# A change to a kernel

A Trainium2 kernel in raw Bass. Each change is traced through the code before it is run; then its result is given, and at the end why.

## The inputs

From the reference program:

~~~python
kernel_name = 'mk_decoder_postln_d2_seqx_r4_0cd960'
~~~

The reference program's inputs, by name, type and shape:

~~~text
x: float32 [8, 256, 512]
ctx_2048: float32 [8, 256, 512]
mask_Bx1x2048_fk1: float32 [8, 1, 512]
L0_attn_q_out: float32 [512, 512]
L0_attn_k_out: float32 [512, 512]
L0_attn_v_out: float32 [512, 512]
L0_attn_w_out: float32 [512, 512]
L0_xattn_Wq: float32 [256, 256]
L0_xattn_bq: float32 [256]
L0_xattn_Wk: float32 [256, 256]
L0_xattn_bk: float32 [256]
L0_xattn_Wv: float32 [256, 256]
L0_xattn_bv: float32 [256]
L0_ffn_W_router: float32 [512, 8]
L0_ffn_W_gate: float32 [512, 1376]
L0_ffn_W_up: float32 [512, 1376]
L0_ffn_W_down: float32 [1376, 512]
L0_ffn_sA_gate: float32 [512, 8]
L0_ffn_sB_gate: float32 [8, 1376]
L0_ffn_sA_up: float32 [512, 8]
L0_ffn_sB_up: float32 [8, 1376]
L0_ffn_sA_down: float32 [1376, 8]
L0_ffn_sB_down: float32 [8, 512]
L0_ffn_A_gate: float32 [8, 512, 8]
L0_ffn_B_gate: float32 [8, 8, 1376]
L0_ffn_A_up: float32 [8, 512, 8]
L0_ffn_B_up: float32 [8, 8, 1376]
L0_ffn_A_down: float32 [8, 1376, 8]
L0_ffn_B_down: float32 [8, 8, 512]
L0_ffn_expert_bias: float32 [8]
L1_attn_W_dq: float32 [512, 128]
L1_attn_W_uq: float32 [128, 512]
L1_attn_q_ln_g: float32 [128]
L1_attn_q_ln_b: float32 [128]
L1_attn_W_dkv: float32 [512, 128]
L1_attn_W_ukv: float32 [128, 1024]
L1_attn_kv_ln_g: float32 [128]
L1_attn_kv_ln_b: float32 [128]
L1_attn_W_o: float32 [512, 512]
L1_xattn_Wq: float32 [512, 2048]
L1_xattn_Wk: float32 [512, 512]
L1_xattn_Wv: float32 [512, 512]
L1_xattn_Wo: float32 [2048, 512]
L1_xattn_q_norm_w: float32 [128]
L1_xattn_k_norm_w: float32 [128]
L1_ffn_router_w: float32 [512, 8]
L1_ffn_gate_w: float32 [8, 512, 512]
L1_ffn_up_w: float32 [8, 512, 512]
L1_ffn_down_w: float32 [8, 512, 512]
L1_ffn_shared_gate_w: float32 [512, 512]
L1_ffn_shared_up_w: float32 [512, 512]
L1_ffn_shared_down_w: float32 [512, 512]
~~~

## The kernel

This version passes the check below. Parts that the changes do not touch are left out, as marked.

~~~python
from contextlib import ExitStack
import concourse.bass as bass
from concourse import mybir
F32 = mybir.dt.float32
BF16 = mybir.dt.bfloat16
F32R = mybir.dt.float32r
ALU = mybir.AluOpType
ACT = mybir.ActivationFunctionType
AX = mybir.AxisListType
P = 128
B = 8
T = 256
D = 512
KC = D // P
TT = T // P
TURNS = B // 2
H = 16
DH = D // H
# ... lines 19 to 21 left out
    def __init__(self, base, turn, turns, first=0):
        self.base, self.per, self.at, self.first = base, [0] * 8, {}, first
        for use, bank in turn:
            self.at[use] = (bank, self.per[bank])
            self.per[bank] += 1
        self.after = [n + turns * per for n, per in zip(base, self.per)]
    def bank(self, use):
        return self.at[use][0]
    def before(self, use, turn):
        bank, nth = self.at[use]
        return turn * self.per[bank] + (self.base[bank] + nth - self.first * self.per[bank])
class Segments:
# ... lines 34 to 37 left out
        self.after, self.now = self.last.after, self.loop
    def bank(self, use):
        return self.now.bank(use)
    def before(self, use, turn):
        return self.now.before(use, turn)
    def walk(self, engine, front, sequence):
# ... lines 44 to 46 left out
        with engine.Fori(0, TURNS - 1) as turn:
            sequence(turn, 0, (turn, 1, turn))
            sequence(turn, 1, (turn, 0, turn + 1))
        self.now = self.last
        sequence(TURNS - 1, 0, (TURNS - 1, 1, TURNS - 1))
        sequence(TURNS - 1, 1, None)
# ... lines 53 to 58 stand in the diff
    pairs = [(0, 0), (0, 1), (1, 0)]
    for k, (a, b) in enumerate(pairs):
        ins = pe.matmul(out, stationary[a].bitcast(F32R), moving[b].bitcast(F32R), start=start and k == 0,
                        stop=stop and k == len(pairs) - 1, **more)
    return ins
class Core:
    def __init__(self, nc, ctx):
        self.nc, self.ctx = nc, ctx
        self.banks = ctx.enter_context(nc.psum_tensor("banks", [P, 8, 512], F32))
        self.psum = [self.banks[:, i, :] for i in range(8)]
        self.bank_full = [ctx.enter_context(nc.semaphore(f"bank_full{i}")) for i in range(8)]
        self.bank_free = [ctx.enter_context(nc.semaphore(f"bank_free{i}")) for i in range(8)]
        self.uses = [0] * 8
        self.held, self.held_ctx = [], ctx.enter_context(ExitStack())
        self.ident = ctx.enter_context(nc.sbuf_tensor("ident", [P, P], F32))
        self.ident_bf = ctx.enter_context(nc.sbuf_tensor("ident_bf", [P, P], BF16))
        self.causal = ctx.enter_context(nc.sbuf_tensor("causal", [P, 4, P], BF16))
        self.minus_half = ctx.enter_context(nc.sbuf_tensor("minus_half", [P, 32], F32))
    def semaphore(self, name):
        self.held.append(self.held_ctx.enter_context(self.nc.semaphore(name)))
# ... lines 79 to 87 left out
def constants(core):
    nc = core.nc
    with ExitStack() as ctx:
# ... lines 91 to 93 left out
        def _(pool):
            for bank in range(8):
                pool.sem_inc(core.bank_free[bank], 1)
            pool.memset(core.ident[:, :], 0.0).then_inc(filled, 1)
            pool.memset(core.ident_bf[:, :], 0.0).then_inc(filled, 1)
            pool.memset(core.causal[:, :, :], 0.0).then_inc(filled, 1)
            pool.memset(core.minus_half[:, :], -0.5).then_inc(filled, 1)
            pool.wait_ge(filled, 4)
            pool.affine_select(out=core.ident[:, :], in_=core.ident[:, :], compare_op=ALU.not_equal, fill=1.0,
                               base=0, pattern=[[-1, P]], channel_multiplier=1).then_inc(filled, 1)
            pool.affine_select(out=core.ident_bf[:, :], in_=core.ident_bf[:, :], compare_op=ALU.not_equal,
# ... lines 105 to 109 left out
class Norm:
    def __init__(self, core, name):
# ... lines 112 to 118 left out
        self.loaded = [core.semaphore(f"{name}_x_loaded{u}") for u in range(2)]
# ... lines 120 to 124 left out
def norm_dve(core, norm, uses, turn, u):
    dve = core.nc.vector
    full, free = core.bank_full, core.bank_free
# ... lines 128 to 132 left out
    dve.wait_ge(norm.loaded[u], turn * 16 + 16)
# ... lines 134 to 151 left out
    for j in range(TT):
        dve.wait_ge(norm.rstd_ready, turn * 2 + (u + 1))
        dve.tensor_scalar(z[:, j, :], z[:, j, :], norm.moments[:, j, 0:1], norm.rstd[:, j:j + 1],
                          ALU.subtract, ALU.mult).then_inc(norm.out_ready, 1)
def norm_pool(core, norm, turn, u, steps=Norm.STEPS):
# ... lines 157 to 160 left out
def load_x(core, norm, x_src, b, u):
    core.nc.sync.dma_start(norm.x[:, u], x_src[b].rearrange("(j p) d -> p j d", p=P)).then_inc(norm.loaded[u], 16)
# ... lines 163 to 165 left out
def rows_in_and_out(core, norm, uses, x_src, x_dst, load_context=None, context_free=None):
    sp = core.nc.sync
    def x_free(turn, u):
        bank, n = uses.bank(f"y1.{u}"), uses.before(f"y1.{u}", turn)
# ... lines 170 to 181 left out
            load_x(core, norm, x_src, turn * 2 + (u + 2), u)
            store_x(core, norm, x_dst, turn * 2 + u, turn, u)
    for u in range(2):
# ... lines 185 to 193 stand in the diff
    def front_uses(u):
# ... lines 195 to 213 stand in the diff
    full, free, psum = core.bank_full, core.bank_free, core.psum
    with ExitStack() as ctx:
        core.ctx_stage = ctx
        def sb(tag, shape, dtype=F32):
            return ctx.enter_context(nc.sbuf_tensor(f"{name}_{tag}", shape, dtype))
        def sem(tag):
            return core.semaphore(f"{name}_{tag}")
        norm = Norm(core, name)
        if latent:
# ... lines 223 to 231 left out
            low = sb("low", [P, 4, RANK])
            lowT = sb("lowT", [P, 4, P])
            low_steps = sem("low_steps")
            low_rstd_ready = sem("low_rstd_ready")
        else:
            w_q = sb("w_q", [P, KC, D])
            w_k = sb("w_k", [P, KC, D])
            w_v = sb("w_v", [P, KC, D])
            x_high = sb("x_high", [P, KC, T])
            x_rest = sb("x_rest", [P, KC, T])
            x_steps = sem("x_steps")
# ... lines 243 to 277 stand in the diff
        def wait_full(engine, use, turn):
            engine.wait_ge(full[uses.bank(use)], uses.before(use, turn) + 1)
        def wait_free(engine, use, turn):
# ... lines 281 to 287 stand in the diff
            rows_in_and_out(core, norm, uses, x_src, x_dst)
        @block.gpsimd
        def _(pool):
            if latent:
                pool.dma_start(w_down[:, :, 0:RANK], weights["dq"].rearrange("(c p) n -> p c n", p=P)).then_inc(weights_loaded, 16)
                pool.dma_start(w_down[:, :, RANK:], weights["dkv"].rearrange("(c p) n -> p c n", p=P)).then_inc(weights_loaded, 16)
                pool.dma_start(w_uq[:, :], weights["uq"]).then_inc(weights_loaded, 16)
                pool.dma_start(w_ukv[:, :], weights["ukv"]).then_inc(weights_loaded, 16)
                for j, key in enumerate(("q_g", "kv_g")):
# ... lines 297 to 303 stand in the diff
            def front(turn, u, own):
                if latent:
# ... lines 306 to 319 stand in the diff
                    use = f"xT{j}.{u}"
                    wait_full(act, use, turn)
                    act.copy(xT[:, 2 * j:2 * j + 2, :], psum[uses.bank(use)][:, :].rearrange("p (c t) -> p c t", c=2))\
                        .then_inc(free[uses.bank(use)], 1)
            def take_lowT(turn, u, own):
                use = f"lowT.{u}"
                wait_full(act, use, turn)
                act.wait_ge(weights_loaded, 16 * SMALL)
                for j in range(2):
                    ins = act.activation(lowT[:, 2 * j:2 * j + 2, :],
                                         psum[uses.bank(use)][:, 2 * j * P:(2 * j + 2) * P].rearrange("p (c t) -> p c t", c=2),
                                         ACT.Identity, bias=beta[:, j:j + 1], scale=gamma[:, j:j + 1])
                ins.then_inc(free[uses.bank(use)], 1)
            def front(turn, u, own):
                take_xT(turn, u, own)
                if latent:
                    take_lowT(turn, u, own)
            def sequence(turn, u, following):
                b = turn * 2 + u
                for j in range(2):
                    use = f"q{j}.{u}"
                    wait_full(act, use, turn)
                    act.activation(qT[:, 2 * j:2 * j + 2, :], psum[uses.bank(use)][:, :].rearrange("p (c t) -> p c t", c=2),
                                   ACT.Copy, scale=float(DH) ** -0.5).then_inc(free[uses.bank(use)], 1)
                for j in range(TT):
# ... lines 345 to 374 stand in the diff
                    take_lowT(*following)
            uses.walk(act, front, sequence)
        @block.vector
        def _(dve):
            for key in whole_w:
                dve.wait_ge(loaded[key], 16)
                high_part(dve, high_w[key][:, :, :], whole_w[key][:, :, :]).then_inc(rounded, 1)
                if key in ("q", "k"):
                    split_weight(dve, key)
            def front(turn, u, own):
                b = own * 2 + u
                if not latent:
                    for j in range(2):
                        wait_free(dve, f"xT{j}.{u}", turn)
                    high_part(dve, x_high[:, :, :], xT[:, :, :]).then_inc(x_steps, 1)
                    dve.wait_ge(x_steps, b * 2 + 1)
                    subtract(dve, x_rest[:, :, :], xT[:, :, :], x_high[:, :, :]).then_inc(x_steps, 1)
                    return
                use = f"low.{u}"
# ... lines 394 to 408 left out
                for part in range(4):
                    j, t = part // 2, part % 2
                    ins = dve.tensor_scalar(low[:, part, :], bank[:, (2 * t + j) * P:(2 * t + j + 1) * P],
                                            low_moments[:, part, 0:1], low_rstd[:, part:part + 1],
                                            ALU.subtract, ALU.mult)
# ... lines 414 to 477 stand in the diff
            uses.walk(dve, front, sequence)
        @block.tensor
        def _(pe):
            if latent:
                pe.wait_ge(weights_loaded, 16 * SMALL)
            def done(ins, use):
                ins.then_inc(full[uses.bank(use)], 1)
            def wait_split(key):
                pe.wait_ge(*split_of(key))
            def transpose_x(turn, u, own):
                pe.wait_ge(norm.loaded[u], own * 16 + 16)
                for j in range(2):
                    use = f"xT{j}.{u}"
                    wait_bank(pe, use, turn)
                    for c in range(2):
                        for t in range(TT):
                            d = 2 * j + c
                            ins = pe.transpose(psum[uses.bank(use)][:, (c * TT + t) * P:(c * TT + t + 1) * P],
                                               norm.x[:, u, t, d * P:(d + 1) * P], core.ident[:, :])
                    done(ins, use)
            def low_product(turn, u, own):
                for j in range(2):
                    wait_free(pe, f"xT{j}.{u}", turn)
                use = f"low.{u}"
# ... lines 502 to 506 left out
                done(ins, use)
            def transpose_low(turn, u, own):
                use = f"low.{u}"
                wait_free(pe, use, turn)
                use = f"lowT.{u}"
                wait_bank(pe, use, turn)
                for part in range(4):
                    ins = pe.transpose(psum[uses.bank(use)][:, part * P:(part + 1) * P], low[:, part, :], core.ident[:, :])
                done(ins, use)
            def front(turn, u, own):
                transpose_x(turn, u, own)
                if latent:
                    low_product(turn, u, own)
                    transpose_low(turn, u, own)
# ... lines 521 to 527 stand in the diff
                    for j in range(2):
                        use = f"{key}{j}.{u}"
                        wait_bank(pe, use, turn)
                        for m in range(2):
                            cols = slice((2 * j + m) * P, (2 * j + m + 1) * P)
                            out = psum[uses.bank(use)][:, m * T:(m + 1) * T]
                            if latent:
                                w, low_x = (w_uq, lowT[:, 0:2, :]) if key == "q" else (w_ukv, lowT[:, 2:4, :])
# ... lines 536 to 543 left out
                        done(ins, use)
                for t in range(TT):
                    use = f"v{t}.{u}"
                    wait_bank(pe, use, turn)
                    if latent:
                        ins = pe.matmul(psum[uses.bank(use)][:, :], lowT[:, 2 + t, :], w_ukv[:, D:2 * D], start=True, stop=True)
                    else:
                        wait_split("v")
                        for c in range(KC):
# ... lines 553 to 610 stand in the diff
                    low_product(*following)
# ... lines 612 to 630 stand in the diff
                if latent and following:
                    transpose_low(*following)
            uses.walk(pe, front, sequence)
SIZE = T
CH = SIZE // H
POS = D
PT = POS // P
# ... lines 638 to 658 left out
def xattn_schedule(has_next, only_lead=False):
    steps = []
    def add(step):
        primed = step[0].endswith("'") or step[0].startswith("project")
        if has_next if primed else not only_lead:
            steps.append(step)
# ... lines 665 to 670 left out
        for kind, at in (("maxima", MAXIMA_AT), ("shift", SHIFT_AT)):
# ... lines 672 to 690 left out
def cross_attention_masked(core, name, x_src, ctx_src, x_dst, mask, mask_cols, onehot, weights):
# ... lines 692 to 712 left out
    before = BankUses(core.uses, listed("a", first_steps, ring), 1)
    looped = BankUses(before.after, listed("0", middle, ring) + listed("1", middle, ring), TURNS - 1)
    ending = BankUses(looped.after, listed("0", middle, ring) + listed("1", last, ring), 1)
    core.uses = ending.after
    full, free, psum = core.bank_full, core.bank_free, core.psum
    with ExitStack() as ctx:
        core.ctx_stage = ctx
        def sb(tag, shape, dtype=F32):
            return ctx.enter_context(nc.sbuf_tensor(f"{name}_{tag}", shape, dtype))
        def sem(tag):
            return core.semaphore(f"{name}_{tag}")
        norm = Norm(core, name)
        context = sb("context", [P, 2, TT, POS])
# ... lines 726 to 731 left out
        w_q = sb("w_q", [P, TT, SIZE])
        w_k = sb("w_k", [P, TT, SIZE])
        w_v = sb("w_v", [P, TT, SIZE])
# ... lines 735 to 743 left out
        minus_max = sb("minus_max", [P, 2, 4, PT])
# ... lines 745 to 747 left out
        probs = sb("probs", [P, 8, POS])
        heads_out = sb("heads_out", [P, 2, POS])
        inverse = sb("inverse", [P, POS])
# ... lines 751 to 772 left out
        class At:
            def __init__(self, uses, tag, turn, b, u):
                self.uses, self.tag, self.turn, self.b, self.u = uses, tag, turn, b, u
            def bank(self, use):
                return self.uses.bank(self.tag + use)
            def wait_bank(self, engine, use):
                engine.wait_ge(free[self.bank(use)], self.uses.before(self.tag + use, self.turn) + 1)
            def wait_full(self, engine, use):
                engine.wait_ge(full[self.bank(use)], self.uses.before(self.tag + use, self.turn) + 1)
            def wait_free(self, engine, use):
                engine.wait_ge(free[self.bank(use)], self.uses.before(self.tag + use, self.turn) + 2)
# ... lines 784 to 795 left out
        def _(sp):
# ... lines 797 to 801 left out
            def load(b, u):
                sp.dma_start(context[:, u], ctx_src[b].rearrange("(j p) d -> p j d", p=P)).then_inc(context_loaded[u], 16)
                sp.dma_start(target_mask[:, u, :], mask[b].unsqueeze(0).broadcast_to([P, POS])).then_inc(context_loaded[u], 16)
# ... lines 805 to 808 left out
            def stack(w, b, u):
# ... lines 810 to 818 left out
                sp.dma_start(stacked[w][u][MASK_ROW:MAX_ROW],
                             mask_dram[w, b].unsqueeze(1).broadcast_to([len(PAIRS), H, POS])).then_inc(stacked_ready[w][u], 16)
# ... lines 821 to 856 left out
        def _(act):
# ... lines 858 to 864 left out
            def run(steps, at, b, u):
                for kind, n in steps:
                    if kind == "exp":
                        if n >= 8:
                            c, s = divmod((n - 8) // 4, PT)
                            if s == PT - 1:
                                at.wait_full(act, f"context{c}")
# ... lines 872 to 876 left out
                    if kind in ("shift", "shift'"):
# ... lines 878 to 880 left out
                        act.copy(max_rows[:, n % 2, :], psum[7].bitcast(BF16)[0:PARTS * 4, 0:POS]).then_inc(free[7], 1)
# ... lines 882 to 885 left out
                    if kind in ("project q", "project k") and n in (1, 3):
# ... lines 887 to 891 left out
                        act.copy(parts[:, w, part], (whole, rest)[part][:, :, :]).then_inc(part_ready[part], 1)
                    if kind == "project v":
                        at.wait_free(act, "project v0")
# ... lines 895 to 899 left out
                    if kind == "context" and n % 4 == 3:
                        c = n // 4
                        at.wait_full(act, f"context{c}")
                        act.copy(heads_out[:, c % 2, :], psum[6]).then_inc(free[6], 1)
            every_sequence(act, run)
        @block.vector
        def _(dve):
            dve.wait_ge(masks_loaded, 16)
            dve.tensor_scalar(mask_rest[:, 0, 0], mask_rows[:, :], NEG / SCALE, None, ALU.mult).then_inc(mask_split, 1)
            dve.tensor_scalar(mask_rest[:, 1, 0], mask_rows[:, :], 1.0, None, ALU.subtract).then_inc(mask_split, 1)
# ... lines 910 to 917 left out
            def run(steps, at, b, u):
                nb = b + 1
                for kind, n in steps:
# ... lines 921 to 925 left out
                    if kind in ("maxima", "maxima'"):
# ... lines 927 to 932 left out
                        dve.tensor_tensor(max_rest[:, :, :], by_tile, max_parts[:, :, 0, :], ALU.subtract).then_inc(max_steps, 1)
# ... lines 934 to 936 left out
                        dve.tensor_tensor(max_parts[:, :, 2, :], max_rest[:, :, :], max_parts[:, :, 1, :], ALU.subtract).then_inc(max_steps, 1)
# ... lines 938 to 1082 left out
E = 8
# ... lines 1084 to 1087 left out
NLP = 96
# ... lines 1089 to 1109 left out
def feed_forward_lora(core, name, x_src, x_dst, weights):
# ... lines 1111 to 1120 left out
    uses = BankUses(core.uses, turn_uses, TURNS)
    core.uses = uses.after
    full, free, psum = core.bank_full, core.bank_free, core.psum
    with ExitStack() as ctx:
        core.ctx_stage = ctx
        def sb(tag, shape, dtype=F32):
            return ctx.enter_context(nc.sbuf_tensor(f"{name}_{tag}", shape, dtype))
        def sem(tag):
            return core.semaphore(f"{name}_{tag}")
# ... lines 1130 to 1138 left out
        bias = sb("bias", [P, E])
# ... lines 1140 to 1148 left out
        scores = sb("scores", [P, TT, E])
# ... lines 1150 to 1155 left out
        low = sb("low", [P, TT, 2, NLP])
        lowT = sb("lowT", [NLP, 2, T])
# ... lines 1158 to 1176 left out
        def wait_bank(engine, use, turn):
            engine.wait_ge(free[uses.bank(use)], uses.before(use, turn) + 1)
        def wait_full(engine, use, turn):
            engine.wait_ge(full[uses.bank(use)], uses.before(use, turn) + 1)
        def wait_free(engine, use, turn):
            engine.wait_ge(free[uses.bank(use)], uses.before(use, turn) + 2)
        def columns(k):
            return slice(k * PART, min((k + 1) * PART, F0))
        def width(j):
# ... lines 1186 to 1324 left out
        def _(pe):
            pe.wait_ge(first_loaded, 32)
            with pe.Fori(0, TURNS) as turn:
                for u in range(2):
                    def done(ins, use):
                        ins.then_inc(full[uses.bank(use)], 1)
# ... lines 1331 to 1349 left out
                    def dense(j):
# ... lines 1351 to 1358 left out
                        for g, (high, rest) in enumerate(((w_gate, gate_rest), (w_up, up_rest))):
                            for c in range(KC):
                                split_matmul(pe, psum[uses.bank(use)][0:m, g * T:(g + 1) * T], (high[:, c, cols], rest[:, c, cols]),
                                             (x_high[:, c, :], x_rest[:, c, :]), start=g == 0 and c == 0, stop=False,
                                             skip_group_check=True)
# ... lines 1364 to 1396 left out
                    for t in range(TT):
# ... lines 1398 to 1411 left out
                        ins = pe.matmul(psum[uses.bank(use)][:, :], hAT[:, t * P:(t + 1) * P], b_down[:, :], start=False, stop=True,
                                        skip_group_check=True)
                        done(ins, use)
HD = 128
G = 4
HG = H // G
S1 = 256
QUEUE = 3
def cross_attention_grouped(core, name, x_src, ctxT_src, x_dst, weights):
# ... lines 1421 to 1436 left out
    uses = BankUses(core.uses, turn_uses, TURNS)
    core.uses = uses.after
    full, free, psum = core.bank_full, core.bank_free, core.psum
    with ExitStack() as ctx:
        core.ctx_stage = ctx
        def sb(tag, shape, dtype=F32):
            return ctx.enter_context(nc.sbuf_tensor(f"{name}_{tag}", shape, dtype))
        def sem(tag):
            return core.semaphore(f"{name}_{tag}")
        norm = Norm(core, name)
        w_q = sb("w_q", [P, KC, H * HD])
        w_k = sb("w_k", [P, KC, G * HD])
        w_v = sb("w_v", [P, KC, G * HD])
        w_o = sb("w_o", [P, H, D])
        gains = sb("gains", [P, 2])
        gain = sb("gain", [P, 1])
        context = sb("context", [P, 2, KC, S1])
# ... lines 1454 to 1459 left out
        qT = sb("qT", [P, 2, HG, T])
        k_rows = sb("k_rows", [P, TT, G * HD])
        kT = sb("kT", [P, G, S1])
        v = sb("v", [P, TT, G * HD])
        row_max = sb("row_max", [P, H, TT])
        minus_max = sb("minus_max", [P, H, TT])
        probs = sb("probs", [P, QUEUE, TT, S1])
        probsT = sb("probsT", [P, QUEUE, TT, T])
        sums = sb("sums", [P, H, TT])
        inverse = sb("inverse", [P, H, TT])
        inverse_rows = sb("inverse_rows", [P, QUEUE, TT, P])
        spread = sb("spread", [P, 2, T])
        ctxT = sb("ctxT", [P, H, T])
# ... lines 1473 to 1482 left out
        max_ready = sem("max_ready")
        inverted = sem("inverted")
        inverse_spread = sem("inverse_spread")
        def wait_bank(engine, use, turn):
            engine.wait_ge(free[uses.bank(use)], uses.before(use, turn) + 1)
        def wait_full(engine, use, turn):
            engine.wait_ge(full[uses.bank(use)], uses.before(use, turn) + 1)
        def wait_free(engine, use, turn):
            engine.wait_ge(free[uses.bank(use)], uses.before(use, turn) + 2)
# ... lines 1492 to 1509 left out
        def _(act):
# ... lines 1511 to 1519 left out
            with act.Fori(0, TURNS) as turn:
                for u in range(2):
# ... lines 1522 to 1558 left out
                    for s in range(H + 2):
                        if s < H:
# ... lines 1561 to 1564 left out
                            for t in range(TT):
                                ins = act.activation(probs[:, s % QUEUE, t, :], psum[uses.bank(use)][:, t * S1:(t + 1) * S1], ACT.Exp,
                                                     bias=minus_max[:, s, t:t + 1], scale=rroot[:, s // HG, s % HG, t:t + 1],
                                                     accum_out=sums[:, s, t:t + 1])
# ... lines 1569 to 1652 left out
        def _(pe):
            with pe.Fori(0, TURNS) as turn:
                for u in range(2):
                    b = turn * 2 + u
                    def done(ins, use):
                        ins.then_inc(full[uses.bank(use)], 1)
                    def rows(use, left, w, cols):
# ... lines 1660 to 1769 left out
NS = NT + E - 1
ROUTER = 96
AT_ONCE = 4
BUFFERS = 3
# ... lines 1774 to 1781 left out
def mixture(core, name, x_src, x_dst, slot_x, slot_y, weights):
    nc, psum = core.nc, core.psum
    XT, GATE, UP, DOWN = 0, 2, 4, 6
    LAST = NT + NS - 1
    with ExitStack() as ctx:
        def sb(tag, shape, dtype=F32):
            return ctx.enter_context(nc.sbuf_tensor(f"{name}_{tag}", shape, dtype))
        def sem(tag):
            return core.semaphore(f"{name}_{tag}")
        rows = sb("rows", [P, NT + NS, D])
# ... lines 1792 to 1801 left out
        before = sb("before", [P, P], BF16)
# ... lines 1803 to 1815 left out
        index = sb("index", [P, NT], mybir.dt.uint32)
# ... lines 1817 to 1868 left out
        def _(sp):
# ... lines 1870 to 1877 left out
            done = []
            for e in range(E):
# ... lines 1880 to 1882 left out
                if e == BUFFERS:
                    done = [sp.value_load(expert_end[0:1, k:k + 1], min_val=NT, max_val=NT + NS) for k in range(E - BUFFERS)]
# ... lines 1885 to 1973 left out
        def _(dve):
# ... lines 1975 to 2071 left out
            def normalise(k):
                for t in range(k * GROUP, (k + 1) * GROUP):
                    if t == k * GROUP:
                        dve.wait_ge(rstd_ready, k + 1)
                    dve.tensor_scalar(rows[:, t, :], rows[:, t, :], moments[:, t, 0:1], rstd[:, t:t + 1],
                                      ALU.subtract, ALU.mult).then_inc(out_ready, 1)
# ... lines 2078 to 2188 left out
        core = Core(nc, ctx)
# ... lines 2190 to 2224 left out
        for key, name in names.items():
            laid[f"{short}_{key}"] = i[prefix + name]
    for key, value in ffn0_layout(i).items():
# ... lines 2228 to 2240 left out
~~~

## The check

Each version is built for the chip and then run in the instruction-level simulator with its race detector on. The run must end, and the outputs must be finite and agree with the reference within bounds. A version can fail by a data race, a semaphore race, a deadlock, NaN or inf, wrong values, a read of memory that it has not written, or a refusal by the build. The simulator fills memory that was never written with NaN and refuses most reads of bytes that still belong to an earlier tile.

## Change 1, to the kernel above

~~~diff
--- before.py
+++ after.py
@@ -53,6 +53,8 @@
         self.now = self.loop
 def high_part(engine, out, x):
     return engine.tensor_copy(out.bitcast(F32R), x)
+def high_part_act(act, out, x):
+    return act.copy(out.bitcast(F32R), x)
 def subtract(engine, out, x, part):
     return engine.tensor_tensor(out.bitcast(F32R), x, part, ALU.subtract)
 def split_matmul(pe, out, stationary, moving, start, stop, **more):
@@ -185,9 +187,11 @@
         store_x(core, norm, x_dst, 2 * (TURNS - 1) + u, TURNS - 1, u)
     for u in range(2):
         sp.wait_ge(norm.stored[u], 16 * TURNS + 1)
-UNITS = 12
+PAIRS_OF_HEADS = H // 2
 LAG = 3
-FRONT_AT = UNITS + 1
+FRONT_AT = PAIRS_OF_HEADS + 1
+RING = 4
+SPAN = 3 * P
 RANK = D // 4
 def self_attention(core, name, x_src, x_dst, weights, latent):
     nc = core.nc
@@ -195,19 +199,19 @@
         xT = [(f"xT0.{u}", 0), (f"xT1.{u}", 1)]
         return (xT, [(f"low.{u}", 2)], [(f"lowT.{u}", 3)]) if latent else (xT, [], [])
     def sequence_uses(u, following):
-        out = [(f"q0.{u}", 6), (f"q1.{u}", 7), (f"k0.{u}", 0), (f"k1.{u}", 1), (f"v0.{u}", 2), (f"v1.{u}", 3)]
+        out = [(f"q0.{u}", 0), (f"q1.{u}", 1), (f"k0.{u}", 2), (f"k1.{u}", 3), (f"v0.{u}", 6), (f"v1.{u}", 7)]
         xT, low, lowT = front_uses(1 - u) if following else ([], [], [])
-        for n in range(UNITS + LAG + 1):
-            if n < UNITS:
-                out.append((f"S{n}.{u}", n % 4))
-            if LAG <= n < UNITS + LAG:
-                out.append((f"T{n - LAG}.{u}", 4 + n % 2))
+        for n in range(PAIRS_OF_HEADS + LAG + 1):
+            if n < PAIRS_OF_HEADS:
+                out += [(f"S{n}_{i}.{u}", 2 * (n % 2) + i) for i in range(2)]
+            if LAG <= n < PAIRS_OF_HEADS + LAG:
+                out.append((f"T{n - LAG}.{u}", 4))
             m = n - LAG - 1
-            if m >= 0 and m % 3 == 2:
-                out += [(f"R{m // 3}.{u}", 7), (f"O{m // 3}.{u}", 6)]
+            if m >= 0 and m % 2 == 1:
+                out.append((f"O{m // 2}.{u}", 6 + m // 2 % 2))
             if n == FRONT_AT:
                 out += xT
-        return out + low + [(f"y0.{u}", 4), (f"y1.{u}", 5)] + lowT
+        return out + low + [(f"y0.{u}", 6), (f"y1.{u}", 7)] + lowT
     uses = Segments(core.uses, [use for group in front_uses(0) for use in group],
                     sequence_uses(0, True) + sequence_uses(1, True), sequence_uses(0, True) + sequence_uses(1, False))
     core.uses = uses.after
@@ -243,35 +247,30 @@
         w_o = sb("w_o", [P, KC, D])
         xT = sb("xT", [P, KC, T])
         qT = sb("qT", [P, 4, T])
-        k_of_head = sb("k_of_head", [P, H, T])
+        kT = sb("kT", [P, 4, T])
         v = sb("v", [P, TT, D])
-        minus_max = sb("minus_max", [P, UNITS, 4])
-        sums = sb("sums", [P, 4, 8])
-        inverse = sb("inverse", [P, 4, 8])
-        inverse_rows = sb("inverse_rows", [P, 2, 8, DH])
-        probs = sb("probs", [P, 3, 512])
-        probsT = sb("probsT", [P, 2, 4, 3 * P])
-        spread = sb("spread", [P, 2, T])
-        ctxT = sb("ctxT", [P, 4, T])
-        if not latent:
-            ctx_high = sb("ctx_high", [P, 4, T])
-            ctx_rest = sb("ctx_rest", [P, 4, T])
-            ctx_steps = sem("ctx_steps")
-        whole_w = {} if latent else {"q": w_q, "k": w_k, "v": w_v, "o": w_o}
+        minus_max = sb("minus_max", [P, PAIRS_OF_HEADS, 2, TT])
+        sums = sb("sums", [P, PAIRS_OF_HEADS, 2, TT])
+        inverse = sb("inverse", [P, PAIRS_OF_HEADS, 2, TT])
+        probs = sb("probs", [P, RING, 2, SPAN])
+        probsT = sb("probsT", [P, 2, 4, SPAN])
+        ctx_high = sb("ctx_high", [P, 4, T])
+        ctx_rest = sb("ctx_rest", [P, 4, T])
+        ctx_rounded = sem("ctx_rounded")
+        whole_w = {"o": w_o} if latent else {"q": w_q, "k": w_k, "v": w_v, "o": w_o}
         high_w = {key: sb(f"w_{key}_high", [P, KC, D]) for key in whole_w}
         rest_w = {key: sb(f"w_{key}_rest", [P, KC, D]) for key in whole_w}
-        loaded = {key: sem(f"w_{key}_loaded") for key in {**whole_w, "o": w_o}}
-        if not latent:
-            rounded = sem("w_rounded")
-            split_by = [sem("w_split_by_dve"), sem("w_split_by_pool")]
+        loaded = {key: sem(f"w_{key}_loaded") for key in whole_w}
+        rounded = sem("w_rounded")
+        split_by = {"dve": sem("w_split_by_dve"), "pool": sem("w_split_by_pool")}
+        order_of_split = {"o": ("pool", 1)} if latent else {"q": ("dve", 1), "k": ("dve", 2), "v": ("pool", 1), "o": ("pool", 2)}
         def split_of(key):
-            n = "qkvo".index(key)
-            return split_by[n // 2], n % 2 + 1
+            engine, n = order_of_split[key]
+            return split_by[engine], n
         weights_loaded = sem("weights_loaded")
-        k_cleared = sem("k_cleared")
         max_ready = sem("max_ready")
         inverse_ready = sem("inverse_ready")
-        inverse_spread = sem("inverse_spread")
+        normalised = sem("normalised")
         SMALL = 8
         def wait_bank(engine, use, turn):
             engine.wait_ge(free[uses.bank(use)], uses.before(use, turn) + 1)
@@ -281,7 +280,7 @@
             engine.wait_ge(free[uses.bank(use)], uses.before(use, turn) + 2)
         block = ctx.enter_context(nc.Block())
         def split_weight(engine, key):
-            engine.wait_ge(rounded, "qkvo".index(key) + 1)
+            engine.wait_ge(rounded, list(whole_w).index(key) + 1)
             subtract(engine, rest_w[key][:, :, :], whole_w[key][:, :, :], high_w[key][:, :, :]).then_inc(split_of(key)[0], 1)
         @block.sync
         def _(sp):
@@ -297,7 +296,6 @@
                     pool.dma_start(gamma[:, j:j + 1], weights[key].rearrange("(p a) -> p a", a=1)).then_inc(weights_loaded, 16)
                 for j, key in enumerate(("q_b", "kv_b")):
                     pool.dma_start(beta[:, j:j + 1], weights[key].rearrange("(p a) -> p a", a=1)).then_inc(weights_loaded, 16)
-            pool.memset(k_of_head[:, :, :], 0.0).then_inc(k_cleared, 1)
             for key in ("v", "o"):
                 if key in whole_w:
                     split_weight(pool, key)
@@ -306,14 +304,27 @@
                     pool.wait_ge(low_steps, (own * 2 + u) * 4 + 4)
                     pool.tensor_tensor(low_rstd[:, :], low_vareps[:, :], core.minus_half[:, 0:4], ALU.pow)\
                         .then_inc(low_rstd_ready, 1)
+            def normalise(b, p):
+                pool.wait_ge(inverse_ready, b * PAIRS_OF_HEADS + (p + 1))
+                pool.tensor_tensor(probs[:, p % RING, 0, 0:P], probs[:, p % RING, 0, 0:P],
+                                   inverse[:, p, 0, 0:1].broadcast_to([P, P]), ALU.mult)
+                for i in range(2):
+                    if i == 1:
+                        pool.tensor_scalar(probs[:, p % RING, i, 0:P], probs[:, p % RING, i, 0:P],
+                                           inverse[:, p, i, 0:1], None, ALU.mult)
+                    ins = pool.tensor_scalar(probs[:, p % RING, i, P:SPAN], probs[:, p % RING, i, P:SPAN],
+                                             inverse[:, p, i, 1:2], None, ALU.mult)
+                ins.then_inc(normalised, 1)
             def sequence(turn, u, following):
+                for p in range(PAIRS_OF_HEADS):
+                    normalise(turn * 2 + u, p)
                 if following:
                     front(*following)
                 norm_pool(core, norm, turn, u)
             uses.walk(pool, front, sequence)
         @block.scalar
         def _(act):
-            for key, w in {**whole_w, "o": w_o}.items():
+            for key, w in whole_w.items():
                 act.dma_start(w[:, :, :], weights[key].rearrange("(c p) n -> p c n", p=P)).then_inc(loaded[key], 16)
             def take_xT(turn, u, own):
                 for j in range(2):
@@ -345,30 +356,28 @@
                     use = f"v{j}.{u}"
                     wait_full(act, use, turn)
                     act.copy(v[:, j, :], psum[uses.bank(use)][:, :]).then_inc(free[uses.bank(use)], 1)
-                def exps(n):
-                    use, c, k = f"S{n}.{u}", n // 3, n % 3
-                    act.wait_ge(max_ready, b * UNITS + (n + 1))
-                    if n >= 3:
-                        wait_full(act, f"T{n - 3}.{u}", turn)
-                    heads, width = (4, P) if k == 0 else (2, T)
-                    for i in range(heads):
-                        at = i if k == 0 else 4 + 2 * (k - 1) + i
-                        ins = act.activation(probs[:, n % 3, i * width:(i + 1) * width],
-                                       psum[uses.bank(use)][:, i * width:(i + 1) * width], ACT.Exp,
-                                       bias=minus_max[:, n, i:i + 1], accum_out=sums[:, c, at:at + 1])
-                    ins.then_inc(free[uses.bank(use)], 1)
-                def spread_out(c):
-                    use = f"R{c}.{u}"
+                def exps(p):
+                    act.wait_ge(max_ready, b * PAIRS_OF_HEADS + (p + 1))
+                    if p >= RING:
+                        wait_full(act, f"T{p - RING}.{u}", turn)
+                    for i in range(2):
+                        use = f"S{p}_{i}.{u}"
+                        bank = psum[uses.bank(use)]
+                        act.activation(probs[:, p % RING, i, 0:P], bank[:, 0:P], ACT.Exp,
+                                       bias=minus_max[:, p, i, 0:1], accum_out=sums[:, p, i, 0:1])
+                        act.activation(probs[:, p % RING, i, P:SPAN], bank[:, P:SPAN], ACT.Exp,
+                                       bias=minus_max[:, p, i, 1:2], accum_out=sums[:, p, i, 1:2])\
+                            .then_inc(free[uses.bank(use)], 1)
+                def round_ctx(c):
+                    use = f"O{c}.{u}"
                     wait_full(act, use, turn)
-                    if c >= 2:
-                        wait_free(act, f"O{c - 2}.{u}", turn)
-                    act.copy(spread[:, c % 2, :], psum[uses.bank(use)][:, 0:T]).then_inc(free[uses.bank(use)], 1)
-                for n in range(UNITS + LAG + 1):
-                    if n < UNITS:
+                    high_part_act(act, ctx_high[:, c, :], psum[uses.bank(use)][:, 0:T]).then_inc(ctx_rounded, 1)
+                for n in range(PAIRS_OF_HEADS + LAG + 1):
+                    if n < PAIRS_OF_HEADS:
                         exps(n)
                     m = n - LAG - 1
-                    if m >= 0 and m % 3 == 2:
-                        spread_out(m // 3)
+                    if m >= 0 and m % 2 == 1:
+                        round_ctx(m // 2)
                     if n == FRONT_AT and following:
                         take_xT(*following)
                 if latent and following:
@@ -414,64 +423,42 @@
                 ins.then_inc(free[uses.bank(use)], 1)
             def sequence(turn, u, following):
                 b = turn * 2 + u
-                dve.wait_ge(k_cleared, 1)
                 for j in range(2):
                     use = f"k{j}.{u}"
                     wait_full(dve, use, turn)
-                    for i in range(4):
-                        rows = slice(DH * i, DH * i + DH)
-                        ins = dve.tensor_copy(k_of_head[rows, 8 * j + i:8 * j + i + 5:4, :],
-                                              psum[uses.bank(use)][rows, :].rearrange("p (c t) -> p c t", c=2))
-                    ins.then_inc(free[uses.bank(use)], 1)
-                def row_max(n):
-                    use, k = f"S{n}.{u}", n % 3
-                    wait_full(dve, use, turn)
-                    heads = 4 if k == 0 else 2
-                    dve.tensor_reduce(minus_max[:, n, 0:heads],
-                                      psum[uses.bank(use)][:, :].rearrange("p (h s) -> p h s", h=heads),
-                                      AX.X, ALU.max, negate=True).then_inc(max_ready, 1)
-                def probs_out(n):
-                    use, c, k = f"T{n}.{u}", n // 3, n % 3
+                    dve.tensor_copy(kT[:, 2 * j:2 * j + 2, :], psum[uses.bank(use)][:, :].rearrange("p (c t) -> p c t", c=2))\
+                        .then_inc(free[uses.bank(use)], 1)
+                def row_max(p):
+                    for i in range(2):
+                        wait_full(dve, f"S{p}_{i}.{u}", turn)
+                    banks = core.banks[:, 2 * (p % 2):2 * (p % 2) + 2, :]
+                    dve.tensor_reduce(minus_max[:, p, :, 0], banks[:, :, 0:P], AX.X, ALU.max, negate=True)
+                    dve.tensor_reduce(minus_max[:, p, :, 1], banks[:, :, P:SPAN], AX.X, ALU.max, negate=True).then_inc(max_ready, 1)
+                def invert(p):
+                    wait_free(dve, f"S{p}_1.{u}", turn)
+                    dve.reciprocal(inverse[:, p], sums[:, p]).then_inc(inverse_ready, 1)
+                def probs_out(p):
+                    use, c, j = f"T{p}.{u}", p // 2, p % 2
                     wait_full(dve, use, turn)
                     if c >= 2:
                         wait_full(dve, f"O{c - 2}.{u}", turn)
-                    if k == 0:
-                        out = probsT[:, c % 2, :, 0:P]
-                    else:
-                        out = probsT[:, c % 2, 2 * (k - 1):2 * k, P:3 * P]
-                    dve.tensor_copy(out, psum[uses.bank(use)][:, :].rearrange("p (h s) -> p h s", h=4 if k == 0 else 2))\
+                    dve.tensor_copy(probsT[:, c % 2, 2 * j:2 * j + 2, :], core.banks[:, 4:6, 0:SPAN])\
                         .then_inc(free[uses.bank(use)], 1)
-                def invert(c):
-                    wait_free(dve, f"S{3 * c + 2}.{u}", turn)
-                    dve.reciprocal(inverse[:, c, :], sums[:, c, :]).then_inc(inverse_ready, 1)
-                    dve.wait_ge(inverse_ready, b * 4 + (c + 1))
-                    if c >= 2:
-                        wait_full(dve, f"R{c - 2}.{u}", turn)
-                    dve.tensor_copy(inverse_rows[:, c % 2], inverse[:, c, :].unsqueeze(2).broadcast_to([P, 8, DH]))\
-                        .then_inc(inverse_spread, 1)
-                def scale_ctx(c):
+                def rest_of_ctx(c):
                     use = f"O{c}.{u}"
                     wait_full(dve, use, turn)
-                    wait_free(dve, f"R{c}.{u}", turn)
-                    dve.tensor_tensor(ctxT[:, c, :], psum[uses.bank(use)][:, 0:T], spread[:, c % 2, :], ALU.mult)\
-                        .then_inc(free[uses.bank(use)], 1)
-                    if latent:
-                        return
-                    wait_free(dve, use, turn)
-                    high_part(dve, ctx_high[:, c, :], ctxT[:, c, :]).then_inc(ctx_steps, 1)
-                    dve.wait_ge(ctx_steps, b * 8 + (2 * c + 1))
-                    subtract(dve, ctx_rest[:, c, :], ctxT[:, c, :], ctx_high[:, c, :]).then_inc(ctx_steps, 1)
-                for n in range(UNITS + LAG + 1):
-                    if n < UNITS:
+                    dve.wait_ge(ctx_rounded, b * 4 + (c + 1))
+                    subtract(dve, ctx_rest[:, c, :], psum[uses.bank(use)][:, 0:T], ctx_high[:, c, :]).then_inc(free[uses.bank(use)], 1)
+                for n in range(PAIRS_OF_HEADS + LAG + 1):
+                    if n < PAIRS_OF_HEADS:
                         row_max(n)
-                    if LAG <= n < UNITS + LAG:
-                        m = n - LAG
-                        if m % 3 == 2:
-                            invert(m // 3)
-                        probs_out(m)
+                    if 1 <= n <= PAIRS_OF_HEADS:
+                        invert(n - 1)
+                    if LAG <= n < PAIRS_OF_HEADS + LAG:
+                        probs_out(n - LAG)
                     m = n - LAG - 1
-                    if m >= 0 and m % 3 == 2:
-                        scale_ctx(m // 3)
+                    if m >= 0 and m % 2 == 1:
+                        rest_of_ctx(m // 2)
                 if following:
                     front(*following)
                 norm_dve(core, norm, uses, turn, u)
@@ -521,7 +508,7 @@
             def sequence(turn, u, following):
                 b = turn * 2 + u
                 if latent:
-                    wait_bank(pe, f"v1.{u}", turn)
+                    wait_bank(pe, f"k1.{u}", turn)
                 else:
                     pe.wait_ge(x_steps, b * 2 + 2)
                 for key in ("q", "k"):
@@ -553,58 +540,55 @@
                             ins = split_matmul(pe, psum[uses.bank(use)][:, :], [part[:, c, t * P:(t + 1) * P] for part in (x_high, x_rest)],
                                                (high_w["v"][:, c, :], rest_w["v"][:, c, :]), start=c == 0, stop=c == KC - 1)
                     done(ins, use)
-                def scores(n):
-                    use, c, k = f"S{n}.{u}", n // 3, n % 3
-                    if n == 0:
-                        for w in ("q0", "q1", "k0", "k1", "v0", "v1"):
+                def scores(p):
+                    c, j = p // 2, p % 2
+                    if p == 0:
+                        for w in ("q0", "q1", "k0", "k1"):
                             wait_free(pe, f"{w}.{u}", turn)
+                    for i in range(2):
+                        use = f"S{p}_{i}.{u}"
+                        wait_bank(pe, use, turn)
+                        pe.matmul(psum[uses.bank(use)][:, 0:SPAN].rearrange("p (k s) -> p k s", k=3)[:, 0:3:2, :], core.ident_bf[:, :],
+                                  core.causal[:, 0:2, :], start=True, stop=False, skip_group_check=True)
+                    for t in range(TT):
+                        for i in range(2):
+                            use, rows = f"S{p}_{i}.{u}", slice(DH * (2 * j + i), DH * (2 * j + i) + DH)
+                            ins = pe.matmul(psum[uses.bank(use)][:, 0:P] if t == 0 else psum[uses.bank(use)][:, P:SPAN],
+                                            qT[rows, c, t * P:(t + 1) * P], kT[rows, c, 0:(t + 1) * P],
+                                            start=False, stop=True, skip_group_check=True)
+                            if t == 1:
+                                done(ins, use)
+                def transposes(p):
+                    use = f"T{p}.{u}"
                     wait_bank(pe, use, turn)
-                    bank = psum[uses.bank(use)]
-                    if k == 0:
-                        pe.matmul(bank[:, :], qT[:, c, 0:P], k_of_head[:, 4 * c:4 * c + 4, 0:P], start=True, stop=False)
-                        ins = pe.matmul(bank[:, :], core.ident_bf[:, :], core.causal[:, :, :], start=False, stop=True)
-                    else:
-                        h = 4 * c + 2 * (k - 1)
-                        pe.matmul(bank[:, :], qT[:, c, P:T], k_of_head[:, h:h + 2, :], start=True, stop=False)
-                        ins = pe.matmul(bank[:, :].rearrange("p (h s) -> p h s", h=2)[:, :, P:T], core.ident_bf[:, :],
-                                        core.causal[:, 0:2, :], start=False, stop=True)
-                    done(ins, use)
-                def transposes(n):
-                    use, c, k = f"T{n}.{u}", n // 3, n % 3
-                    wait_bank(pe, use, turn)
-                    wait_free(pe, f"S{n}.{u}", turn)
-                    for j in range(4):
-                        ins = pe.transpose(psum[uses.bank(use)][:, j * P:(j + 1) * P],
-                                           probs[:, n % 3, j * P:(j + 1) * P], core.ident[:, :])
+                    pe.wait_ge(normalised, b * PAIRS_OF_HEADS + (p + 1))
+                    for i in range(2):
+                        for k in range(3):
+                            ins = pe.transpose(psum[4 + i][:, k * P:(k + 1) * P],
+                                               probs[:, p % RING, i, k * P:(k + 1) * P], core.ident[:, :])
                     done(ins, use)
                 def context(c):
-                    use = f"R{c}.{u}"
-                    wait_bank(pe, use, turn)
-                    pe.wait_ge(inverse_spread, b * 4 + (c + 1))
-                    for t in range(TT):
-                        ins = pe.transpose(psum[uses.bank(use)][:, t * P:(t + 1) * P],
-                                           inverse_rows[:, c % 2, 4 * t:4 * t + 4, :].rearrange("p h d -> p (h d)"),
-                                           core.ident[:, :])
-                    done(ins, use)
                     use = f"O{c}.{u}"
                     wait_bank(pe, use, turn)
-                    for k in (1, 2):
-                        wait_free(pe, f"T{3 * c + k}.{u}", turn)
+                    wait_free(pe, f"T{2 * c + 1}.{u}", turn)
+                    if c == 0:
+                        for w in ("v0", "v1"):
+                            wait_free(pe, f"{w}.{u}", turn)
                     for i in range(4):
                         pe.matmul(psum[uses.bank(use)][DH * i:DH * i + DH, 0:T], v[:, 0, (4 * c + i) * DH:(4 * c + i + 1) * DH],
                                   probsT[:, c % 2, i, 0:T], start=True, stop=False)
                     for i in range(4):
                         ins = pe.matmul(psum[uses.bank(use)][DH * i:DH * i + DH, P:T], v[:, 1, (4 * c + i) * DH:(4 * c + i + 1) * DH],
-                                        probsT[:, c % 2, i, T:3 * P], start=False, stop=True)
+                                        probsT[:, c % 2, i, T:SPAN], start=False, stop=True)
                     done(ins, use)
-                for n in range(UNITS + LAG + 1):
-                    if n < UNITS:
+                for n in range(PAIRS_OF_HEADS + LAG + 1):
+                    if n < PAIRS_OF_HEADS:
                         scores(n)
-                    if LAG <= n < UNITS + LAG:
+                    if LAG <= n < PAIRS_OF_HEADS + LAG:
                         transposes(n - LAG)
                     m = n - LAG - 1
-                    if m >= 0 and m % 3 == 2:
-                        context(m // 3)
+                    if m >= 0 and m % 2 == 1:
+                        context(m // 2)
                     if n == FRONT_AT and following:
                         transpose_x(*following)
                 if latent and following:
@@ -612,19 +596,10 @@
                 for t in range(TT):
                     use = f"y{t}.{u}"
                     wait_bank(pe, use, turn)
-                    if latent:
-                        pe.wait_ge(loaded["o"], 16)
-                        if t == 0:
-                            wait_free(pe, f"O3.{u}", turn)
-                    else:
-                        wait_split("o")
+                    wait_split("o")
                     for c in range(4):
-                        if latent:
-                            ins = pe.matmul(psum[uses.bank(use)][:, :], ctxT[:, c, t * P:(t + 1) * P], w_o[:, c, :],
-                                            start=c == 0, stop=c == 3)
-                            continue
                         if t == 0 and c >= 2:
-                            pe.wait_ge(ctx_steps, b * 8 + (2 * c + 2))
+                            wait_free(pe, f"O{c}.{u}", turn)
                         ins = split_matmul(pe, psum[uses.bank(use)][:, :], [part[:, c, t * P:(t + 1) * P] for part in (ctx_high, ctx_rest)],
                                            (high_w["o"][:, c, :], rest_w["o"][:, c, :]), start=c == 0, stop=c == 3)
                     done(ins, use)
~~~

### Trace

1. The diff, hunk by hunk.
   - `high_part_act`: a ScalarE copy into an F32R view.
   - Constants: `PAIRS_OF_HEADS` = 8, `LAG` 3, `FRONT_AT` 9, `RING` 4, `SPAN` 384.
   - Uses: q on banks 0,1; k on 2,3; v on 6,7; S pairs on 0-3; T on 4; O and y on 6,7.
   - Buffers: `kT`, an 8-slot `probs`, `ctx_high`/`ctx_rest` in both modes, `ctx_rounded`, `normalised`; `w_o` is split in latent mode.
   - Pool: `k_cleared` goes, `normalise` comes.
   - Act: `exps` per pair, `round_ctx`.
   - DVE: `kT` copy, `row_max`, `invert`, two-bank `probs_out`, `rest_of_ctx`.
   - PE: `scores`, `transposes`, `context`, and the y waits.

2. Bank ledger for one sequence.
   - Bank 0: q0, S0_0, S2_0, S4_0, S6_0, next xT0. Bank 1 is alike.
   - Bank 2: k0, S1_0, S3_0, S5_0, S7_0, low. Bank 3: k1, S1_1..S7_1, lowT.
   - Bank 4: T0..T7. Bank 6: v0, O0, O2, y0. Bank 7: v1, O1, O3, y1.
   - PE issues in this order. Each use has one `full` and one `free` increment: S from `exps`, T from `probs_out`, O from `rest_of_ctx`. Act no longer frees O, because `round_ctx` increments `ctx_rounded`.

3. Bank 5 is in no use list, yet `psum[4 + i]` writes it. Can the next pair overwrite unread bytes? `transposes(p)` waits on bank 4's free, which comes from one `tensor_copy` reading `core.banks[:, 4:6, 0:SPAN]`, so that count covers both banks. `done` sits on the last transpose, into bank 5, and matmuls complete in program order. At a stage boundary the protection is the end of the earlier block; its code is not printed, but SBUF tensors are reused across the same boundary.

4. Scores, p=0. The mask matmul has `start=True` and writes columns 0:128 and 256:384 through `[:, 0:3:2, :]`, against moving shape [P,2,128]. Its start clears the whole bank's bits. The t=0 product adds into 0:128. The t=1 product spans 128:384: it overwrites 128:256, whose bits are clear, and adds onto the mask at 256:384. That is queries 128..255 against keys 0..255 with the diagonal block masked. All 384 columns are written.

5. Do K=32 matmuls at rows 0,32 (p=0) and 64,96 (p=1) meet in one bank? The Trainium skill's PSUM page says different row tiles may not write one bank together. Here i=0 goes to bank 0 and i=1 to bank 1 for p=0, and to banks 2 and 3 for p=1, each with a single row slice. The mask matmul uses all rows, so it shares rows with either tile. Reuse at p+2 passes `wait_bank`. Row starts 0, 32, 64 and 96 are all tile positions. Operands `qT[rows]` and `kT[rows]` share a start partition, and head 4c+2j+i matches its 32 rows.

6. `scores(0)` waits for q0, q1, k0, k1. The v waits moved: `context(0)` waits for v0 and v1, and v's first reader is there. `kT` and `qT` are rewritten only after the next k or q full, behind all scores of this b. `v` is rewritten after the next v full, behind `context(3)`. The removed `k_cleared` guarded zero rows that 32-row products no longer need.

7. `row_max(p)` waits both S banks. Its input is [P,2,128] then [P,2,256], its output [P,2], and `max_ready` reaches 8b+p+1 on the second reduce of a FIFO engine. `exps` reads bias `[p,i,t]` after that, so no ACT/DVE overlap arises on those banks. `minus_max[p]` for the next b is rewritten after `invert(p)` saw S{p}_1 freed.

8. Ring. `exps(4)` waits T0 full, which follows `normalised` and the PE reads of slot 0. `exps(7)` waits T3. The next b's `exps(0)` reuses slot 0, last held by pair 4; act has passed `round_ctx(3)`, which waits O3 full, after transposes 7.

9. `normalise(b,p)` waits `inverse_ready` 8b+p+1. `invert` waits S{p}_1 free, set by the last of the four activations, so `sums[p]` and all of `probs` have landed. Pool scales (i=0, 0:128), (0, 128:384), (1, 0:128), (1, 128:384): four disjoint regions, each once, with inverses [0,0], [0,1], [1,0], [1,1]. Is the uncounted `tensor_tensor` covered by the last increment? Each Q7 core takes instructions in turn on its own partitions and completion needs all cores, so yes. The broadcast scalar shape [P,128] agrees, and all operands are in SBUF. `inverse[p]` is rewritten in b+1 after DVE waited T{p} full, which follows `normalised`.

10. `probsT`: pair p fills heads 2j, 2j+1 with [P,2,384]. Blocks are keys0/q0, keys0/q1, keys1/q1. `context` uses 0:256 with v[:,0] and 256:384 with v[:,1] into P:T, which is correct. Reuse at c=2 waits O0 full. For the next b, `rest_of_ctx(2)` and `(3)` have already waited O2 and O3. `wait_free` T{2c+1} also covers T{2c}, the same bank.

11. Possible cycle, n=5: PE scores(5) needs exps(3); transposes(2) needs invert(2), done at DVE n=3; context(0) needs probs_out(1), done at DVE n=4. Act exps(5) needs row_max(5) and T1 full, then round_ctx(0) needs O0. DVE row_max(5), invert(4), probs_out(2), then rest_of_ctx(0). Every need points to earlier work. At n=9 `transpose_x` needs S6 freed; at n=11 context(3) needs T7 freed at DVE n=10. At n=0 PE needs q0, q1, k0 and k1 freed, which Act and DVE do ahead of their loops. No cycle appears.

12. Ctx. Act reads O and increments `ctx_rounded`; DVE waits 4b+c+1 before reading the same bank, so the two readers never overlap. `subtract` has one PSUM input and writes SBUF. PE's y0 wait implies O0 and O2 freed, and `context(3)`'s bank wait implied O1 freed. `wait_free` O3 covers c=3. `ctx_high[c]` is rewritten after the next O full, behind the y products. A ScalarE output viewed as F32R is new here; ScalarE computes in FP32 and writes SBUF, while the Trainium skill does not say how F32R rounds there.

13. Latent. `whole_w` = {o}: DVE raises `rounded` to 1, Pool waits index 0 + 1 and raises `split_by["pool"]` to 1, and PE waits that. The other mode expects q,k at dve 1,2 and v,o at pool 1,2, matching both loops. `wait_bank k1` follows lowT on bank 3, replacing v1's former role. Space: this mode gains about 16 KiB of `w_o` parts, 4 of ctx and 6 of probs, against 12+2+2 KiB removed; the other mode, with twelve 8 KiB weight tensors, shrinks by about 14 KiB.

14. Weighing. No unordered access, miscount or shape fault was found. The riskiest new access is the pair read of banks 4 and 5 under bank 4's semaphore, closed by the single `tensor_copy` whose `.then_inc(free[uses.bank(use)], 1)` gates both. Residual doubt lies in the ScalarE F32R output and the unprinted stage boundary for bank 5. The forecast is a pass.

Verdict before the run: it passes the check (chance of passing: 83 in 100).

### Result

The version passed the check. It also gave the right result on a Trainium2 chip.

## Why change 1 passed

A near version read memory that it had not written, or went out of bounds:

~~~text
RuntimeError: Attempt to read data for sbuf tensor a1_lowT (id: 130) accessed memory that's potentially conflicting with
  - f0_w_gate (line 1102, 
~~~

From that version to this one:

~~~diff
--- before.py
+++ after.py
@@ -509,5 +509,5 @@
                 b = turn * 2 + u
                 if latent:
-                    wait_bank(pe, f"v1.{u}", turn)
+                    wait_bank(pe, f"k1.{u}", turn)
                 else:
                     pe.wait_ge(x_steps, b * 2 + 2)
~~~

The most fragile spot is the latent branch's first read of `lowT`. PE's q products read `lowT[:, 0:2, :]`, which ScalarE writes in `take_lowT`. That routine's only signal is the free increment of the bank holding the `lowT` use, bank 3. The next use of bank 3 is now k1, so `wait_bank(pe, f"k1.{u}", turn)` waits until `lowT` has been evacuated. PE's q0 and q1 waits cover only banks 0 and 1, freed by `take_xT`.

The near version kept `wait_bank(pe, f"v1.{u}", turn)`. The new use list puts v1 on bank 7, whose previous use is y1 or, in the first sequence, an earlier stage's use. Nothing there counts `take_lowT`. The message names a read of `a1_lowT` over bytes of `f0_w_gate`: likely PE's first q product of stage a1, before ScalarE had written the buffer. The message, as printed, does not name the instruction.

In the kernel before the change v1 stood on bank 3, directly behind `lowT`, so the same old line was sufficient. The deciding rule comes from the code: a bank's free count proves an evacuation of another bank only where the counted increment comes after that evacuation, and here none does. The full version passed the simulator and gave the right result on the chip.

The trace in hindsight. The forecast was right. Step 13 decided the near version's point: "`wait_bank k1` follows lowT on bank 3, replacing v1's former role", resting on the ledger of step 2. It took one line, and the weighing ranked banks 4 and 5 as riskiest instead. One remark in step 2 is false: "Act no longer frees O" supposes that Act freed O before, but in the old code `scale_ctx` on DVE freed O and Act's `spread_out` freed only R. The ledger does not depend on it, since O is freed once, by DVE, in both versions. The recounted space sums of step 13 hold: latent mode grows by 16+4+6-12-2-2 = 10 KiB, and the other falls by 14 KiB. The result settles the doubt over the ScalarE F32R copy for this kernel. Step 3 rested on the unprinted stage boundary for bank 5; the pass and the chip result show no fault there, without showing the code that orders it.

To carry over. When PSUM uses are moved between banks, check each wait on a bank's free count that also stands in for an SBUF buffer being written, here `lowT`: the awaited count must still include the increment of the evacuation that writes that buffer, or one ordered behind it.
